# A change to a kernel

A Trainium2 kernel in raw Bass. Each change is traced through the code before it is run; then its result is given, and at the end why.

## The inputs

From the reference program:

~~~python
kernel_name = 'mk_decoder_preln_d1_seqx_r4_2f26c4'
~~~

The reference program's inputs, by name, type and shape:

~~~text
x: float32 [1, 2048, 256]
ctx_1024: float32 [1, 1601, 256]
L0_attn_W_qkv: float32 [256, 768]
L0_attn_b_qkv: float32 [768]
L0_attn_ln_w: float32 [256]
L0_attn_ln_b: float32 [256]
L0_xattn_Wq: float32 [256, 256]
L0_xattn_bq: float32 [256]
L0_xattn_Wk: float32 [256, 256]
L0_xattn_bk: float32 [256]
L0_xattn_Wv: float32 [256, 256]
L0_xattn_bv: float32 [256]
L0_xattn_Wo: float32 [256, 256]
L0_xattn_bo: float32 [256]
L0_ffn_Wq: float32 [256, 256]
L0_ffn_bq: float32 [256]
L0_ffn_Wk: float32 [256, 256]
L0_ffn_bk: float32 [256]
L0_ffn_Wv: float32 [256, 256]
L0_ffn_bv: float32 [256]
L0_ffn_Wo: float32 [256, 256]
L0_ffn_bo: float32 [256]
L0_ffn_router_w: float32 [256, 1]
L0_ffn_router_b: float32 [1]
L0_ffn_W1: float32 [4, 256, 1024]
L0_ffn_b1: float32 [4, 1024]
L0_ffn_W2: float32 [4, 1024, 256]
L0_ffn_b2: float32 [4, 256]
L0_ffn_ln1_g: float32 [256]
L0_ffn_ln1_b: float32 [256]
L0_ffn_ln2_g: float32 [256]
L0_ffn_ln2_b: float32 [256]
~~~

## The kernel

This version passes the check below. Parts that the changes do not touch are left out, as marked.

~~~python
import concourse.bass as bass
from concourse import mybir
from contextlib import ExitStack
def decoder_layer_kernel(nc, io, out):
    fp32, fp16, i32 = mybir.dt.float32, mybir.dt.float16, mybir.dt.int32
    ALU = mybir.AluOpType
    ACT = mybir.ActivationFunctionType
    AX = mybir.AxisListType
    P = 128
    T, C = io["x"].shape[1:]
    S_CTX = io["ctx_1024"].shape[1]
    NT = T // P
    KC = C // P
    GRP = 4
    NG = NT // GRP
    QG = GRP * P
    EPS = 1e-5
    SPAN = 64
    BAND_SCALE = 1.0 / float((C * SPAN) ** 0.5)
    H, D = 16, C // 16
    SLOT = 64
    MROW = 3 * D
    NCT = -(-S_CTX // P)
    CTX_LAST = S_CTX - (NCT - 1) * P
    ctx = ExitStack()
    with ctx:
        def sb(name, shape, dt=fp32):
            return ctx.enter_context(nc.sbuf_tensor(name, shape, dt))
        def sems(*names):
            return {n: ctx.enter_context(nc.semaphore(n)) for n in names}
        x_sb = sb("x_sb", [P, NT, C])
        src_sb = sb("src_sb", [P, NT, C])
# ... lines 33 to 36 left out
        p_arena = sb("p_arena", [P, 4 * 1024])
# ... lines 38 to 42 left out
        ROWS = ["xattn_bq", "xattn_bk", "xattn_bv", "xattn_bo", "ffn_bq", "ffn_bk", "ffn_bv", "ffn_bo",
                "ffn_router_w", "ffn_ln1_g", "ffn_ln1_b", "ffn_ln2_g", "ffn_ln2_b"]
        rows = sb("rows", [P, len(ROWS), C])
        def row(name, n=1):
            i = ROWS.index(name)
            return rows[:, i:i + n, :].rearrange("p n c -> p (n c)")
# ... lines 49 to 55 left out
        E, F = io["L0_ffn_W1"].shape[0], io["L0_ffn_W1"].shape[2]
        FC = F // P
# ... lines 58 to 60 left out
        def carve(arena, at, *shape):
            n = 1
            for k in shape:
                n *= k
            v = arena[:, at:at + n]
            if len(shape) == 2:
                v = v.rearrange("p (a b) -> p a b", b=shape[1])
            if len(shape) == 3:
                v = v.rearrange("p (a b c) -> p a b c", b=shape[1], c=shape[2])
            return v
# ... lines 71 to 79 left out
        xin = carve(p_arena, 0, 2, C)
        xT = carve(p_arena, 512, 2, KC, P)
        s_pair = [ctx.enter_context(nc.psum_tensor(f"s_pair{i}", [P, 1024], fp32)) for i in range(2)]
        singles = [ctx.enter_context(nc.psum_tensor(f"bank{i}", [P, 512], fp32)) for i in range(4, 8)]
        def bank(i):
            return s_pair[i // 2][:, (i % 2) * 512:(i % 2 + 1) * 512] if i < 4 else singles[i - 4][:, :]
# ... lines 86 to 91 left out
        def ticks(eng, n, depth, tick, head=GRP, unroll=GRP):
            loops = (n - head) // unroll
            for t in range(head):
                tick(t, t % unroll)
            with eng.Fori(head // unroll, head // unroll + loops) as g:
                for r in range(unroll):
                    tick(g * unroll + r, r)
            for t in range(head + loops * unroll, n + depth):
                tick(t, t % unroll)
        def tile_at(t, stage, n):
            if isinstance(t, int) and not 0 <= t - stage < n:
                return None
            return t - stage
        def some(t, least=1):
            return not isinstance(t, int) or t >= least
        block = ctx.enter_context(nc.Block())
        def norm_aggr(dve, ring, steps):
            dve.bn_aggr(mean_var[:, ring, :], stat6[:, ring, :]).then_inc(steps, 1)
        def norm_root(act, ring, steps, count, roots):
            act.wait_ge(steps, count + 2)
            act.activation(rstd[:, ring:ring + 1], mean_var[:, ring, 1:2], ACT.Sqrt, bias=eps_col[:, :]).then_inc(roots, 1)
        def norm_apply(dve, i, ring, source, dest, steps, count, roots):
            dve.wait_ge(roots, i + 1)
            dve.reciprocal(rstd[:, ring:ring + 1], rstd[:, ring:ring + 1]).then_inc(steps, 1)
            dve.wait_ge(steps, count + 3)
            dve.tensor_scalar(dest, source, mean_var[:, ring, 0:1], rstd[:, ring:ring + 1],
                              ALU.subtract, ALU.mult).then_inc(steps, 1)
# ... lines 119 to 122 left out
            def tick(t, r):
                if (i := tile_at(t, 3, NT)) is not None:
                    pe.wait_ge(s["band_st"], i + 1)
                    if some(i):
                        pe.wait_ge(s["band_out"], 5 * i)
                    q, prev = (r - 3) % 4, (r - 4) % 4
                    pe.matmul(bank(7)[:, 0:C], band_st[:, q % 2, 0:P], band_v[:, q, :], start=True, stop=False)
                    pe.matmul(bank(7)[:, 0:C], band_st[:, q % 2, P:2 * P], band_v[:, prev, :],
                              start=False, stop=True).then_inc(s["band_av"], 1)
                if (i := tile_at(t, 2, NT)) is not None:
                    pe.wait_ge(s["band_qkv"], 2 * i + 2)
                    if some(i):
                        pe.wait_ge(s["band_st"], i)
                    q, prev = (r - 2) % 4, (r - 3) % 4
                    for part, keys in ((0, q), (1, prev)):
                        for k in range(KC):
                            last = pe.matmul(bank(6)[:, part * P:(part + 1) * P], band_qk[:, keys, KC + k, :],
                                             band_qk[:, q, k, :], start=k == 0, stop=k == KC - 1)
                    last.then_inc(s["band_s"], 1)
                if (i := tile_at(t, 1, NT)) is not None:
                    pe.wait_ge(s["band_xT"], i + 1)
                    if some(i - 1):
                        pe.wait_ge(s["band_qkv"], 2 * (i - 1))
                    q = (r - 1) % 2
                    for f in range(4):
                        for k in range(KC):
                            pe.matmul(bank(2 + q)[:, f * P:(f + 1) * P], w_band[:, k, f * P:(f + 1) * P], xT[:, q, k, :],
                                      start=k == 0, stop=k == KC - 1)
                    for k in range(KC):
                        last = pe.matmul(bank(4 + q)[:, 0:C], xT[:, q, k, :], w_band[:, k, 2 * C:3 * C],
                                         start=k == 0, stop=k == KC - 1)
                    last.then_inc(s["band_qkv_ps"], 1)
                if (i := tile_at(t, 0, NT)) is not None:
                    pe.wait_ge(s["band_ln"], 4 * i + 4)
                    if some(i - 1):
                        pe.wait_ge(s["band_xT"], i - 1)
                    q = r % 2
                    for k in range(KC):
                        last = pe.transpose(bank(q)[:, k * P:(k + 1) * P], xin[:, q, k * P:(k + 1) * P], ident[:, :])
                    last.then_inc(s["band_xT_ps"], 1)
            ticks(pe, NT, 3, tick)
        def band_scalar(act):
            act.wait_ge(s["const"], 1)
            def tick(t, r):
                if (i := tile_at(t, 3, NT)) is not None:
                    norm_root(act, 2 + (r - 3) % 2, s["band_out"], 5 * i, s["band_root"])
                if (i := tile_at(t, 0, NT)) is not None:
                    norm_root(act, r % 2, s["band_ln"], 4 * i, s["band_ln_root"])
                    act.wait_ge(s["band_xT_ps"], i + 1)
                    if some(i - 1):
                        act.wait_ge(s["band_qkv_ps"], i - 1)
                    act.activation(xT[:, r % 2, :, :], bank(r % 2)[:, 0:C].rearrange("p (k t) -> p k t", k=KC),
                                   ACT.Copy).then_inc(s["band_xT"], 1)
            ticks(act, NT, 3, tick)
        def band_vector(dve):
# ... lines 178 to 180 left out
            def tick(t, r):
                if isinstance(t, int) and t == GRP - 1:
                    dve.wait_ge(s["ld_x"], 16)
                o = bank(7)[:, 0:C]
                q3 = (r - 3) % 2
                if (i := tile_at(t, 3, NT)) is not None:
                    dve.wait_ge(s["band_av"], i + 1)
                    dve.bn_stats(stat6[:, 2 + q3, :], o).then_inc(s["band_out"], 1)
                if (i := tile_at(t, 0, NT)) is not None:
                    dve.bn_stats(stat6[:, r % 2, :], x_sb[:, i, :]).then_inc(s["band_ln"], 1)
                    dve.wait_ge(s["band_ln"], 4 * i + 1)
                if (i := tile_at(t, 3, NT)) is not None:
                    dve.wait_ge(s["band_out"], 5 * i + 1)
                if (i := tile_at(t, 2, NT)) is not None:
                    dve.wait_ge(s["band_s"], i + 1)
                    if some(i - 1):
                        dve.wait_ge(s["band_av"], i - 1)
                    dve.tensor_tensor(band_st[:, (r - 2) % 2, :], bank(6)[:, 0:2 * P], band_mask[:, :],
                                      ALU.mult).then_inc(s["band_st"], 1)
                if tile_at(t, 3, NT) is not None:
                    norm_aggr(dve, 2 + q3, s["band_out"])
                if tile_at(t, 0, NT) is not None:
                    norm_aggr(dve, r % 2, s["band_ln"])
                if (i := tile_at(t, 3, NT)) is not None:
                    dve.wait_ge(s["band_out"], 5 * i + 2)
                    ring, c = 2 + q3, 5 * i
                    dve.scalar_tensor_tensor(band_tmp[:, q3, :], o, mean_var[:, ring, 0:1], band_rows[:, 1, :],
                                             ALU.subtract, ALU.mult).then_inc(s["band_out"], 1)
                    dve.wait_ge(s["band_root"], i + 1)
                    dve.reciprocal(rstd[:, ring:ring + 1], rstd[:, ring:ring + 1]).then_inc(s["band_out"], 1)
                    dve.wait_ge(s["band_out"], c + 4)
                    dve.wait_ge(s["band_xb"], i + 1)
                    dve.scalar_tensor_tensor(x_sb[:, i, :], band_tmp[:, q3, :], rstd[:, ring:ring + 1], x_sb[:, i, :],
                                             ALU.mult, ALU.add).then_inc(s["band_out"], 1)
                if (i := tile_at(t, 0, NT)) is not None:
                    if some(i - 1):
                        dve.wait_ge(s["band_xT_ps"], i - 1)
                    norm_apply(dve, i, r % 2, x_sb[:, i, :], xin[:, r % 2, :], s["band_ln"], 4 * i, s["band_ln_root"])
                if (i := tile_at(t, 1, NT)) is not None:
                    q = (r - 1) % 4
                    dve.wait_ge(s["band_qkv_ps"], i + 1)
                    dve.tensor_tensor(band_qk[:, q, :, :], bank(2 + q % 2).rearrange("p (f t) -> p f t", f=4),
                                      bqk_col[:, :].unsqueeze(2).broadcast_to([P, 4, P]), ALU.add).then_inc(s["band_qkv"], 1)
                    dve.tensor_tensor(band_v[:, q, :], bank(4 + q % 2)[:, 0:C], band_rows[:, 0, :],
                                      ALU.add).then_inc(s["band_qkv"], 1)
            ticks(dve, NT, 3, tick)
        def band_gpsimd(pool):
            pool.wait_ge(s["ld_band"], 16 * 5)
            def tick(t, r):
                if (i := tile_at(t, 1, NT)) is not None:
                    pool.wait_ge(s["band_ln"], 4 * i + 4)
                    pool.tensor_tensor(x_sb[:, i, :], x_sb[:, i, :], band_rows[:, 2, :], ALU.add).then_inc(s["band_xb"], 1)
            ticks(pool, NT, 1, tick)
        def weights_tensor(pe):
# ... lines 235 to 243 left out
        def weights_scalar(act):
            for w, dest in enumerate((w_xq[:, :, :], w_xkv[:, :, 0:C], w_xkv[:, :, C:2 * C], w_xo[:, :, :])):
                act.wait_ge(s["xw_ps"], w + 1)
                act.activation(dest, bank(w).rearrange("p (k n) -> p k n", k=KC), ACT.Copy).then_inc(s["xw"], 1)
        HEAD = 6
        qk32 = carve(p_arena, 1024, 2, 2 * C)
# ... lines 250 to 252 left out
        aT = carve(p_arena, 3584, 2, KC, P)
        class Stage:
            def __init__(self, name, tiles, weights, width, bias, has_q, has_kv, front=None, loaded=None, beside=False):
# ... lines 256 to 258 left out
                self.s = {n: ctx.enter_context(nc.semaphore(f"{name}_{n}")) for n in (
# ... lines 260 to 264 left out
            def rows(self, t):
                return CTX_LAST if self.loaded and isinstance(t, int) and t == NCT - 1 else P
        def stage_tensor(pe, st):
            z, f, n = st.s, st.f, st.tiles
            def tick(t, r):
                if (i := tile_at(t, f + 2, n)) is not None:
                    q, m = (r - f - 2) % 2, st.rows(i)
                    pe.wait_ge(z["xT"], i + 1)
                    if some(i - 1):
                        pe.wait_ge(z["split"], i - 1)
                    for at in range(0, st.width, 512):
                        w = min(512, st.width - at)
                        dest = bank(st.proj_banks[q]) if at == 0 else bank(5 + 2 * q)
                        for k in range(KC):
                            last = pe.matmul(dest[0:m, 0:w], st.xT[:, q, k, 0:m], st.weights[:, k, at:at + w],
                                             start=k == 0, stop=k == KC - 1)
                    last.then_inc(z["proj"], 1)
                if (i := tile_at(t, f + 1, n)) is not None:
                    q, m = (r - f - 1) % 2, st.rows(i)
                    if st.loaded:
                        pe.wait_ge(z[f"in{q}"], 16 * half(i, r - f - 1) + 16)
                    else:
                        pe.wait_ge(z["ln"], 4 * i + 4)
                    if some(i):
                        pe.wait_ge(z["xT"], i)
                    for k in range(KC):
                        last = pe.transpose(bank(st.xT_bank)[:, k * P:k * P + m], st.xin[0:m, q, k * P:(k + 1) * P], ident[0:m, 0:m])
                    last.then_inc(z["xT_ps"], 1)
                if st.front and (i := tile_at(t, 1, n)) is not None:
                    pe.wait_ge(z["aT"], i + 1)
                    if some(i):
                        pe.wait_ge(z["res"], i)
                    for k in range(KC):
                        last = pe.matmul(bank(1)[:, 0:C], aT[:, (r - 1) % 2, k, :], st.front[:, k, :],
                                         start=k == 0, stop=k == KC - 1)
                    last.then_inc(z["o_ps"], 1)
                if st.front and (i := tile_at(t, 0, n)) is not None:
                    pe.wait_ge(z["at"], i + 1)
                    if some(i):
                        pe.wait_ge(z["aT"], i)
                    for k in range(KC):
                        last = pe.transpose(bank(0)[:, k * P:(k + 1) * P], at_in[:, r % 2, k * P:(k + 1) * P], ident[:, :])
                    last.then_inc(z["aT_ps"], 1)
                if st.has_kv and (i := tile_at(t, f + 3, n)) is not None:
                    q, m = (r - f - 3) % 2, st.rows(i)
                    pe.wait_ge(z["split"], i + 1)
                    pe.wait_ge(z["copy"], i + 1)
                    if some(i):
                        pe.wait_ge(z["kop"], i)
                    for pair in range(H // 2):
                        last = pe.transpose(bank(6).bitcast(fp16)[:, pair * P:pair * P + m],
                                            k_tok[0:m, q, 2 * pair:2 * pair + 2, :].rearrange("p h s -> p (h s)"),
                                            ident16[0:m, 0:m])
                    last.then_inc(z["kT"], 1)
            return tick
        def stage_scalar(act, st):
            z, f, n = st.s, st.f, st.tiles
            def tick(t, r):
                if (i := tile_at(t, f + 1, n)) is not None:
                    q, m = (r - f - 1) % 2, st.rows(i)
                    act.wait_ge(z["xT_ps"], i + 1)
                    if some(i - 1):
                        act.wait_ge(z["proj"], i - 1)
                    act.activation(st.xT[:, q, :, 0:m], bank(st.xT_bank)[:, 0:C].rearrange("p (k t) -> p k t", k=KC)[:, :, 0:m],
                                   ACT.Copy).then_inc(z["xT"], 1)
                if st.front and (i := tile_at(t, f + 1, n)) is not None:
                    act.activation(src_sb[:, i, :], st.xin[:, (r - f - 1) % 2, :], ACT.Copy).then_inc(z["kept"], 1)
                if st.front and (i := tile_at(t, 0, n)) is not None:
                    act.wait_ge(z["aT_ps"], i + 1)
                    if some(i - 1):
                        act.wait_ge(z["o_ps"], i - 1)
                    act.activation(aT[:, r % 2, :, :], bank(0)[:, 0:C].rearrange("p (k t) -> p k t", k=KC),
                                   ACT.Copy).then_inc(z["aT"], 1)
                if (i := tile_at(t, f + 2, n)) is not None:
                    q, m = (r - f - 2) % 2, st.rows(i)
                    act.wait_ge(z["hi"], i + 1)
                    if st.has_q:
                        last = act.activation(q_tok[0:m, i, :, D:2 * D], q_tok[0:m, i, :, 0:D], ACT.Copy)
                    if st.has_kv:
                        last = act.activation(k_tok[0:m, q, :, 2 * D:3 * D], k_tok[0:m, q, :, 0:D], ACT.Copy)
                    last.then_inc(z["copy"], 1)
                if not st.loaded and (i := tile_at(t, f, n)) is not None:
                    norm_root(act, (r - f) % 2, z["ln"], 4 * i, z["root"])
                if st.has_kv and (i := tile_at(t, f + 3, n)) is not None:
                    m = st.rows(i)
                    act.wait_ge(z["kT"], i + 1)
                    act.activation(k_op[:, :, bass.ds(i * P, m)],
                                   bank(6).bitcast(fp16).rearrange("p (h t) -> p h t", t=P)[:, :, 0:m],
                                   ACT.Copy).then_inc(z["kop"], 1)
            return tick
        def stage_vector(dve, st):
# ... lines 356 to 358 left out
            def tick(t, r):
                i, b = tile_at(t, f + 2, n), None if st.loaded else tile_at(t, f, n)
                if i is not None:
                    q, m = (r - f - 2) % 2, st.rows(i)
                    dve.wait_ge(z["proj"], i + 1)
                    dve.tensor_tensor(st.qk[0:m, q, 0:first], bank(st.proj_banks[q])[0:m, 0:first], row(st.bias, first // C)[0:m, :],
                                      ALU.add).then_inc(z["sum"], 1)
                if st.front and b is not None:
                    dve.wait_ge(z["o_ps"], b + 1)
                    dve.wait_ge(z["res_bias"], b + 1)
                    dve.tensor_tensor(x_sb[:, b, :], bank(1)[:, 0:C], x_sb[:, b, :], ALU.add).then_inc(z["res"], 1)
                    dve.wait_ge(z["res"], b + 1)
                if i is not None and st.has_kv:
                    v_ps = bank(5 + 2 * q)[0:m, 0:C] if first == 2 * C else bank(st.proj_banks[q])[0:m, C:2 * C]
                    dve.tensor_tensor(v_aug[0:m, i, :, 0:D], v_ps.rearrange("p (h d) -> p h d", h=H),
                                      row(st.bias, 3)[0:m, first:first + C].rearrange("p (h d) -> p h d", h=H)
                                      if st.has_q else row(st.bias, 2)[0:m, C:2 * C].rearrange("p (h d) -> p h d", h=H),
                                      ALU.add)
                if b is not None:
                    dve.bn_stats(stat6[:, (r - f) % 2, :], x_sb[:, b, :]).then_inc(z["ln"], 1)
                    dve.wait_ge(z["ln"], 4 * b + 1)
                if i is not None:
                    dve.wait_ge(z["sum"], i + 1)
                    parts = []
                    if st.has_q:
                        parts.append((q_tok[0:m, i, :, :], 2 * D, st.qk[0:m, q, 0:C].rearrange("p (h d) -> p h d", h=H)))
                    if st.has_kv:
                        if some(i - 1):
                            dve.wait_ge(z["kT"], i - 1)
                        parts.append((k_tok[0:m, q, :, :], D, st.qk[0:m, q, ck:ck + C].rearrange("p (h d) -> p h d", h=H)))
                    for op, _, full in parts:
                        last = dve.tensor_copy(op[:, :, 0:D], full)
                    last.then_inc(z["hi"], 1)
                    dve.wait_ge(z["hi"], i + 1)
                    for op, lo, full in parts:
                        last = dve.tensor_tensor(op[:, :, lo:lo + D], full, op[:, :, 0:D], ALU.subtract)
                    last.then_inc(z["split"], 1)
                if not st.loaded and (i := tile_at(t, f, n)) is not None:
                    norm_aggr(dve, (r - f) % 2, z["ln"])
                    if some(i - 1):
                        dve.wait_ge(z["xT_ps"], i - 1)
                        if st.front:
                            dve.wait_ge(z["kept"], i - 1)
                    norm_apply(dve, i, (r - f) % 2, x_sb[:, i, :], st.xin[:, (r - f) % 2, :], z["ln"], 4 * i, z["root"])
            return tick
        def stage_gpsimd(pool, st):
            z, f, n = st.s, st.f, st.tiles
            def tick(t, r):
                if st.front and (i := tile_at(t, 0, n)) is not None:
                    if some(i - 1):
                        pool.wait_ge(z["aT_ps"], i - 1)
                    pool.tensor_tensor(x_sb[:, i, :], x_sb[:, i, :], row("xattn_bo"), ALU.add).then_inc(z["res_bias"], 1)
                    pool.tensor_copy(at_in[:, r % 2, :], attn_tok[:, i, :]).then_inc(z["at"], 1)
            ticks(pool, n, f + 3, tick, HEAD, 2)
        def half(i, r):
            return i // 2 if isinstance(i, int) else (i - r % 2) // 2
        def stage_sync(sp, st):
            z, n = st.s, st.tiles
            def tick(t, r):
                m = st.rows(t)
                if some(t - 1):
                    sp.wait_ge(z["xT_ps"], t - 1)
                sp.dma_start(xin[0:m, r % 2, :], st.loaded[bass.ds(t * P, m), :]).then_inc(z[f"in{r % 2}"], 16)
            ticks(sp, n, 0, tick, HEAD, 2)
        ctx_kv = Stage("ctx", NCT, w_xkv, 2 * C, "xattn_bk", has_q=False, has_kv=True, loaded=io["ctx_1024"][0])
        cross_q = Stage("xq", NT, w_xq, C, "xattn_bq", has_q=True, has_kv=False, beside=True)
        self_qkv = Stage("self", NT, w_fqkv, 3 * C, "ffn_bq", has_q=True, has_kv=True, front=w_xo)
        def run_stage(eng, tick_of, st):
            ticks(eng, st.tiles, st.f + 3, tick_of(eng, st), HEAD, 2)
        def run_beside(eng, tick_of, a, b):
            tick_a, tick_b = tick_of(eng, a), tick_of(eng, b)
            def tick(t, r):
                tick_a(t, r)
                tick_b(t, r)
            ticks(eng, a.tiles, b.tiles - a.tiles + 3, tick, HEAD, 2)
        JOBS = NG * H // 2
        AHEAD = 8
        UNITS = 16
        SCALE = float(D) ** -0.5
# ... lines 438 to 446 left out
        class Attention:
            def __init__(self, name, keys):
# ... lines 449 to 452 left out
                self.s = {n: ctx.enter_context(nc.semaphore(f"{name}_{n}")) for n in (
# ... lines 454 to 457 left out
            def builds_at(self, h):
                return {1: ("qa", 2 * h + 3), self.first_ends + 1: ("qb", 2 * h + 2),
                        self.first_ends + 3: ("qa", 2 * h + 4), self.second_ends + 1: ("qb", 2 * h + 3)}
            def maxima_at(self, h, kt, quarter=None):
                first, last = (4 * kt, 4 * kt + 4) if quarter is None else (4 * kt + quarter, 4 * kt + quarter + 1)
                total = 2 * 2 * UNITS
                return [(2 * h + 2 + i // (2 * UNITS), i // 2 % UNITS, i % 2)
                        for i in range(AHEAD + total * first // (4 * self.n), AHEAD + total * last // (4 * self.n))]
            def unit_at(self, h, kt, head):
                return 4 * (self.n * h + kt) + head
        def max_bank_of(r, u, j):
            return max_bank[(2 * UNITS * r + 2 * u + j) % 3]
        def build_count(kind, n):
            if isinstance(n, int) and (kind, n) in (("qa", 0), ("qb", JOBS - 1)):
                return 1 if n == 0 else 2 * JOBS
            return 2 * n if kind == "qa" else 2 * n + 3
        def exists(n):
            return not isinstance(n, int) or n < JOBS
        def steps(eng, step):
            step(0, 0)
            with eng.Fori(0, NG - 1) as g:
                for h in range(1, 4):
                    step(g, h)
                step(g + 1, 0)
            for h in range(1, 4):
                last = step(NG - 1, h)
            return last
        def before(g, h):
            return (g, h - 1) if h else None if isinstance(g, int) and g == 0 else (g - 1, 3)
        FIRST_BUILDS = [("qa", 0), ("qa", 1), ("qb", 0), ("qa", 2), ("qb", 1)]
        def attention_tensor(pe, at):
            z = at.s
            def build(kind, g, r):
                n, pair, tile0 = 8 * g + r, r % 8, 4 * g + 4 * (r // 8)
                if kind == "qb":
                    pe.wait_ge(z["job"], n + 1)
                for q in range(GRP):
                    last = pe.matmul(misc[:, q * P:(q + 1) * P], q_op[:, tile0 + q, pair * P:(pair + 1) * P], ident16[:, :],
                                     start=True, stop=True)
                last.then_inc(z["q_ps"], 1)
# ... lines 498 to 530 left out
            def turn_sums(g, h):
                pe.wait_ge(z["o_sb"], 4 * g + h + 1)
                for q in range(GRP):
                    last = pe.transpose(misc[:, q * P:(q + 1) * P], o_sb[:, q * P:(q + 1) * P], ident[:, :])
                last.then_inc(z["oT"], 1)
# ... lines 536 to 577 left out
        def attention_scalar(act, at):
            z = at.s
            def read_build(kind, g, r):
                act.wait_ge(z["q_ps"], build_count(kind, 8 * g + r))
                if kind == "qa":
                    for j in range(2):
                        rows = slice(SLOT * j, SLOT * (j + 1))
                        last = act.activation(q_max[j][rows, r % 2, :], misc[rows, :], ACT.Copy)
                else:
                    last = act.activation(q_exp[:, (r // 2) % 2, r % 2, :], misc, ACT.Copy)
                last.then_inc(z["q_op"], 1)
            def read_sums(g, h):
                act.wait_ge(z["pv"], at.n * (4 * g + h + 1))
                act.activation(o_sb[:, :], o_bank, ACT.Copy).then_inc(z["o_sb"], 1)
            for kind, r in FIRST_BUILDS:
                read_build(kind, 0, r)
            def step(g, h):
                it, last_step = 4 * g + h, before(g, h)
                for kt, m in at.tiles:
                    for head in range(4):
                        k = at.unit_at(h, kt, head)
                        act.wait_ge(z["score"], 4 * at.n * 4 * g + k + 1)
                        if head == 0 and (kt >= 2 or last_step):
                            act.wait_ge(z["pv"], at.n * it + kt - 1)
                        act.activation(prob[0:m, k % 8, :], score_bank[k % 3][0:m, :], ACT.Exp, scale=SCALE).then_inc(z["exp"], 1)
                    if kt in at.builds_at(h):
                        kind, r = at.builds_at(h)[kt]
                        if exists(8 * g + r):
                            read_build(kind, g, r)
                    if kt == 0 and last_step:
                        read_sums(*last_step)
            steps(act, step)
            read_sums(NG - 1, 3)
        def attention_vector(dve, at):
            z = at.s
            dve.memset(rden[:, :], 1.0).then_inc(z["out"], 1)
            def maxima(g, r, u, j):
                n, (_, width) = 8 * g + r, at.chunks[u % 4]
                dve.wait_ge(z["max_ps"], 2 * (UNITS * n + u) + j + 1)
                dve.tensor_reduce(neg_max[:, r % 2, u // 4, j, u % 4:u % 4 + 1], max_bank_of(r, u, j)[:, 0:width], AX.X, ALU.max,
                                  negate=True).then_inc(z["max"], 1)
                if u == UNITS - 1 and j == 1:
                    dve.wait_ge(z["max"], 2 * UNITS * (n + 1))
                    dve.tensor_reduce(q_tok[:, bass.ds(4 * g + 4 * (r // 8), GRP), 2 * (r % 8):2 * (r % 8) + 2, MROW],
                                      neg_max[:, r % 2, :, :, :], AX.X, ALU.min).then_inc(z["job"], 1)
            def result(g, h):
                it = 4 * g + h
                sums = misc.rearrange("p (q h d) -> p q h d", q=GRP, h=4)
                dve.wait_ge(z["oT"], it + 1)
                dve.reciprocal(rden[:, :].rearrange("p (q h) -> p q h", h=4), sums[:, :, :, D]).then_inc(z["recip"], 1)
                dve.wait_ge(z["recip"], it + 1)
                dve.tensor_tensor(attn_tok[:, bass.ds(4 * g, GRP), h * 4 * D:(h + 1) * 4 * D].rearrange("p q (h d) -> p q h d", h=4),
                                  sums[:, :, :, 0:D],
                                  rden[:, :].rearrange("p (q h) -> p q h", h=4).unsqueeze(3).broadcast_to([P, GRP, 4, D]),
                                  ALU.mult).then_inc(z["out"], 1)
            for r in range(3):
                for u in range(UNITS if r < 2 else AHEAD // 2):
                    for j in range(2):
                        maxima(0, r, u, j)
            def step(g, h):
                last_step = before(g, h)
                for kt, _ in at.tiles:
                    for r, u, j in at.maxima_at(h, kt):
                        if exists(8 * g + r):
                            maxima(g, r, u, j)
                    if kt == 2 and last_step:
                        result(*last_step)
            steps(dve, step)
            result(NG - 1, 3)
        cross = Attention("cross", S_CTX)
        selfa = Attention("selfa", T)
        post = sems(*("post_" + n for n in ("at", "bias", "aT_ps", "aT", "o_ps", "ln", "root", "norm", "apply", "product", "key")))
        post_sum = band_tmp
        product = xin[:, 0, :]
        key = carve(p_arena, 1024, NT)
        def post_gpsimd(pool):
            pool.wait_ge(selfa.s["out"], 4 * NG + 1)
            def tick(t, r):
                if (i := tile_at(t, 0, NT)) is not None:
                    if some(i - 1):
                        pool.wait_ge(post["post_aT_ps"], i - 1)
                    pool.tensor_tensor(src_sb[:, i, :], src_sb[:, i, :], row("ffn_bo"), ALU.add).then_inc(post["post_bias"], 1)
                    pool.tensor_copy(at_in[:, r % 2, :], attn_tok[:, i, :]).then_inc(post["post_at"], 1)
            ticks(pool, NT, 2, tick, HEAD, 2)
        def post_tensor(pe):
            z = post
            def tick(t, r):
                if (i := tile_at(t, 0, NT)) is not None:
                    pe.wait_ge(z["post_at"], i + 1)
                    if some(i):
                        pe.wait_ge(z["post_aT"], i)
                    for k in range(KC):
                        last = pe.transpose(bank(0)[:, k * P:(k + 1) * P], at_in[:, r % 2, k * P:(k + 1) * P], ident[:, :])
                    last.then_inc(z["post_aT_ps"], 1)
                if (i := tile_at(t, 1, NT)) is not None:
                    pe.wait_ge(z["post_aT"], i + 1)
                    if some(i - 1):
                        pe.wait_ge(z["post_ln"], 3 * (i - 1) - 2)
                    for k in range(KC):
                        last = pe.matmul(bank(1 + (r - 1) % 2)[:, 0:C], aT[:, (r - 1) % 2, k, :], w_fo[:, k, :], start=k == 0, stop=k == KC - 1)
                    last.then_inc(z["post_o_ps"], 1)
            ticks(pe, NT, 2, tick, HEAD, 2)
        def post_scalar(act):
            z = post
            def tick(t, r):
                if (i := tile_at(t, 0, NT)) is not None:
                    act.wait_ge(z["post_aT_ps"], i + 1)
                    if some(i - 1):
                        act.wait_ge(z["post_o_ps"], i - 1)
                    act.activation(aT[:, r % 2, :, :], bank(0)[:, 0:C].rearrange("p (k t) -> p k t", k=KC),
                                   ACT.Copy).then_inc(z["post_aT"], 1)
                if (i := tile_at(t, 1, NT)) is not None:
                    q = (r - 1) % 2
                    act.wait_ge(z["post_ln"], 3 * i + 3)
                    act.activation(rstd[:, q:q + 1], mean_var[:, q, 1:2], ACT.Sqrt, bias=eps_col[:, :]).then_inc(z["post_root"], 1)
            ticks(act, NT, 2, tick, HEAD, 2)
        def post_vector(dve):
            z = post
            def tick(t, r):
                i, b = tile_at(t, 1, NT), tile_at(t, 2, NT)
                q, p = (r - 1) % 2, (r - 2) % 2
                if i is not None:
                    if some(i - 1):
                        dve.wait_ge(z["post_norm"], i - 1)
                    dve.wait_ge(z["post_o_ps"], i + 1)
                    dve.wait_ge(z["post_bias"], i + 1)
                    dve.tensor_tensor(post_sum[:, q, :], bank(1 + q)[:, 0:C], src_sb[:, i, :], ALU.add).then_inc(z["post_ln"], 1)
                if b is not None:
                    dve.wait_ge(z["post_root"], b + 1)
                    dve.reciprocal(rstd[:, p:p + 1], rstd[:, p:p + 1]).then_inc(z["post_apply"], 1)
                    dve.scalar_tensor_tensor(post_sum[:, p, :], post_sum[:, p, :], mean_var[:, p, 0:1], row("ffn_ln1_g"),
                                             ALU.subtract, ALU.mult).then_inc(z["post_apply"], 1)
                if i is not None:
                    dve.wait_ge(z["post_ln"], 3 * i + 1)
                    dve.bn_stats(stat6[:, q, :], post_sum[:, q, :]).then_inc(z["post_ln"], 1)
                if b is not None:
                    dve.wait_ge(z["post_apply"], 2 * b + 2)
                    dve.scalar_tensor_tensor(src_sb[:, b, :], post_sum[:, p, :], rstd[:, p:p + 1], row("ffn_ln1_b"),
                                             ALU.mult, ALU.add).then_inc(z["post_norm"], 1)
                    if i is not None:
                        dve.wait_ge(z["post_ln"], 3 * i + 2)
                    if some(b):
                        dve.wait_ge(z["post_key"], b)
                    dve.wait_ge(z["post_norm"], b + 1)
                    dve.tensor_tensor(product, src_sb[:, b, :], row("ffn_router_w"), ALU.mult).then_inc(z["post_product"], 1)
                elif i is not None:
                    dve.wait_ge(z["post_ln"], 3 * i + 2)
                if i is not None:
                    dve.bn_aggr(mean_var[:, q, :], stat6[:, q, :]).then_inc(z["post_ln"], 1)
                if b is not None:
                    dve.wait_ge(z["post_product"], b + 1)
                    dve.tensor_reduce(key[:, bass.ds(b, 1)], product, AX.X, ALU.add).then_inc(z["post_key"], 1)
            ticks(dve, NT, 2, tick, HEAD, 2)
        moe = sems(*("moe_" + n for n in ("weights", "consts", "const_f", "route", "rank_ps", "count_ps", "token_ps",
                                          "rows_stored", "in0", "in1", "res0", "res1", "xT_ps", "xT", "w1", "w2", "b1", "h_ps", "relu",
                                          "y_ps", "kept", "apply", "stored0", "stored1", "ln", "root", "xb")))
        NS = NT + E - 1
        x_rows = nc.dram_tensor("x_rows", [T, C], fp32).ap()
        res_rows = nc.dram_tensor("res_rows", [T, C], fp32).ap()
        w1_sb = k_op[:, :, :].rearrange("p a b -> p (a b)").bitcast(fp32)
        w2_sb = v_aug[:, :, :, :].rearrange("p t h d -> p (t h d)")
        WIDE = KC * F
        w1_use = carve(q_arena, 0, KC, F)
        w2_use = carve(q_arena, WIDE, FC, C)
        hidden = carve(q_arena, 2 * WIDE, 2, FC, P)
        xs_in = carve(q_arena, 2 * WIDE + 2 * F, 2, C)
        xsT = carve(q_arena, 2 * WIDE + 2 * F + 2 * C, 2, KC, P)
        y_out = carve(q_arena, 2 * WIDE + 2 * F + 4 * C, 2, C)
        b2_rows = w_fqkv[:, :, :].rearrange("p k n -> p (k n)")[:, 0:E * C]
        x_kept = carve(q_arena, 2 * WIDE + 2 * F + 6 * C, 2, C)
# ... lines 748 to 750 left out
        def small(*shape):
            n = 1
            for k in shape:
                n *= k
            cut[0] += n
            return carve(p_arena, cut[0] - n, *shape)
# ... lines 757 to 762 left out
        after, slot_f = small(NS, E), small(NS)
# ... lines 764 to 774 left out
        def moe_sync(sp):
            z = moe
            def by_tile(rows):
                return rows.rearrange("(t p) c -> p t c", p=P)
# ... lines 779 to 786 left out
            for g in range(NG):
                sp.wait_ge(post["post_norm"], GRP * (g + 1))
                sp.dma_start(by_tile(x_rows)[:, GRP * g:GRP * (g + 1), :], src_sb[:, GRP * g:GRP * (g + 1), :]).then_inc(z["moe_rows_stored"], 16)
            sp.wait_ge(z["moe_stored0"], 16 * (NS - NS // 2))
            sp.wait_ge(z["moe_stored1"], 16 * (NS // 2))
        def moe_constants(pool):
# ... lines 793 to 798 left out
            pool.affine_select(out=before_token, in_=before_token, compare_op=ALU.is_ge, fill=0.0, base=-1,
                               pattern=[[1, P]], channel_multiplier=-1).then_inc(z["moe_consts"], 1)
            pool.wait_ge(self_qkv.s["ln"], 4 * NT)
            pool.tensor_tensor(x_sb[:, :, :], x_sb[:, :, :], row("ffn_ln2_b").unsqueeze(1).broadcast_to([P, NT, C]),
                               ALU.add).then_inc(moe["moe_xb"], 1)
        def moe_gpsimd(pool):
            z = moe
# ... lines 806 to 841 left out
            def tick(t, r):
                if (i := tile_at(t, 2, NS)) is not None:
                    q = (r - 2) % 2
                    pe.wait_ge(z["moe_xT"], i + 1)
                    pe.wait_ge(z["moe_w1"], i + 1)
                    if some(i - 1):
                        pe.wait_ge(z["moe_relu"], FC * (i - 1))
                    for c in range(FC):
                        for k in range(KC):
                            last = pe.matmul(bank(2 * q + c // 4)[:, (c % 4) * P:(c % 4 + 1) * P], w1_use[:, k, c * P:(c + 1) * P],
                                             xsT[:, q, k, :], start=k == 0, stop=k == KC - 1)
                        last.then_inc(z["moe_h_ps"], 1)
                if (i := tile_at(t, 1, NS)) is not None:
                    q = (r - 1) % 2
                    pe.wait_ge(z[f"moe_in{q}"], 16 * half(i, r - 1) + 16)
                    if some(i - 1):
                        pe.wait_ge(z["moe_xT"], i - 1)
                    for k in range(KC):
                        last = pe.transpose(bank(4 + 3 * q)[:, k * P:(k + 1) * P], xs_in[:, q, k * P:(k + 1) * P], ident[:, :])
                    last.then_inc(z["moe_xT_ps"], 1)
                if (i := tile_at(t, 3, NS)) is not None:
                    q = (r - 3) % 2
                    pe.wait_ge(z["moe_relu"], FC * (i + 1))
                    pe.wait_ge(z["moe_w2"], i + 1)
                    if some(i - 1):
                        pe.wait_ge(z["moe_ln"], 3 * (i - 1) - 2)
                    for c in range(FC):
                        last = pe.matmul(bank(5 + q)[:, 0:C], hidden[:, q, c, :], w2_use[:, c, :], start=c == 0, stop=c == FC - 1)
                    last.then_inc(z["moe_y_ps"], 1)
            ticks(pe, NS, 3, tick, HEAD, 2)
        def moe_scalar(act):
            z = moe
            act.wait_ge(z["moe_weights"], 16 * 3)
            act.wait_ge(s["ld_small"], 16 * 2)
            act.wait_ge(z["moe_route"], ROUTED)
            def tick(t, r):
                if (i := tile_at(t, 1, NS)) is not None:
                    e = act.value_load(slot_expert[0:1, bass.ds(i, 1)], min_val=0, max_val=E - 1)
                if (i := tile_at(t, 2, NS)) is not None:
                    q = (r - 2) % 2
                    act.wait_ge(z["moe_b1"], i + 1)
                    for c in range(FC):
                        if c % 4 == 0:
                            act.wait_ge(z["moe_h_ps"], FC * i + c + 4)
                        act.activation(hidden[:, q, c, :], bank(2 * q + c // 4)[:, (c % 4) * P:(c % 4 + 1) * P], ACT.Relu,
                                       bias=b1_use[:, c:c + 1]).then_inc(z["moe_relu"], 1)
                if (i := tile_at(t, 1, NS)) is not None:
                    act.activation(w1_use.rearrange("p k f -> p (k f)"), w1_sb[:, bass.ds(e * WIDE, WIDE)], ACT.Copy).then_inc(z["moe_w1"], 1)
                    if some(i):
                        act.wait_ge(z["moe_relu"], FC * i)
                    act.activation(b1_use[:, :], b1_col[:, :, :].rearrange("p e c -> p (e c)")[:, bass.ds(e * FC, FC)],
                                   ACT.Copy).then_inc(z["moe_b1"], 1)
                if (i := tile_at(t, 3, NS)) is not None:
                    q = (r - 3) % 2
                    act.wait_ge(z["moe_ln"], 3 * i + 3)
                    act.activation(rstd[:, q:q + 1], mean_var[:, q, 1:2], ACT.Sqrt, bias=eps_col[:, :]).then_inc(z["moe_root"], 1)
            ticks(act, NS, 3, tick, HEAD, 2)
        ROUTED, CHOSEN, ONE_HOT = 35, 9, 26
        def moe_vector(dve):
# ... lines 901 to 960 left out
            dve.wait_ge(z["moe_route"], 23 + E)
            dve.tensor_reduce(slot_f, after[:, :, 1:E], AX.X, ALU.add).then_inc(z["moe_route"], 1)
            dve.wait_ge(z["moe_route"], 24 + E)
            dve.tensor_copy(slot_expert, slot_f).then_inc(z["moe_route"], 1)
            dve.wait_ge(z["moe_token_ps"], 1)
            dve.tensor_scalar(empty, token_ps, 0.0, float(T + 1), ALU.is_equal, ALU.mult).then_inc(z["moe_route"], 1)
            dve.wait_ge(z["moe_route"], 26 + E)
            dve.tensor_tensor(token_f, token_ps, empty, ALU.add).then_inc(z["moe_route"], 1)
            dve.wait_ge(z["moe_route"], 27 + E)
            dve.tensor_scalar(gather_f, token_f, -1.0, float(T - 1), ALU.add, ALU.min).then_inc(z["moe_route"], 1)
            dve.tensor_scalar(token_f, token_f, -1.0, None, ALU.add).then_inc(z["moe_route"], 1)
            dve.wait_ge(z["moe_route"], 28 + E)
            dve.tensor_copy(gather_row, gather_f).then_inc(z["moe_route"], 1)
# ... lines 974 to 977 left out
            def tick(t, r):
                expert_of = {}
                for stage in (1, 2):
                    if (i := tile_at(t, stage, NS)) is not None:
                        expert_of[stage] = dve.value_load(slot_expert[0:1, bass.ds(i, 1)], min_val=0, max_val=E - 1)
                if (i := tile_at(t, 1, NS)) is not None:
                    dve.wait_ge(z["moe_xT_ps"], i + 1)
                    dve.tensor_copy(xsT[:, (r - 1) % 2, :, :], bank(4 + 3 * ((r - 1) % 2))[:, 0:C].rearrange("p (k t) -> p k t", k=KC)).then_inc(z["moe_xT"], 1)
                if (i := tile_at(t, 4, NS)) is not None:
                    q = r % 2
                    dve.wait_ge(z["moe_root"], i + 1)
                    dve.reciprocal(rstd[:, q:q + 1], rstd[:, q:q + 1]).then_inc(z["moe_apply"], 1)
                    dve.scalar_tensor_tensor(y_out[:, q, :], y_out[:, q, :], mean_var[:, q, 0:1], row("ffn_ln2_g"),
                                             ALU.subtract, ALU.mult).then_inc(z["moe_apply"], 1)
                    dve.wait_ge(z["moe_apply"], 3 * i + 2)
                    dve.wait_ge(z[f"moe_res{q}"], 16 * half(i, r) + 16)
                    dve.scalar_tensor_tensor(y_out[:, q, :], y_out[:, q, :], rstd[:, q:q + 1], res_in[:, q, :],
                                             ALU.mult, ALU.add).then_inc(z["moe_apply"], 1)
                if (i := tile_at(t, 3, NS)) is not None:
                    q = (r - 3) % 2
                    dve.wait_ge(z["moe_y_ps"], i + 1)
                    dve.wait_ge(z["moe_kept"], i + 1)
                    if some(i - 1):
                        dve.wait_ge(z[f"moe_stored{q}"], 16 * half(i - 2, r - 3) + 16)
                    dve.tensor_tensor(y_out[:, q, :], bank(5 + q)[:, 0:C], x_kept[:, q, :], ALU.add).then_inc(z["moe_ln"], 1)
                    dve.wait_ge(z["moe_ln"], 3 * i + 1)
                    dve.bn_stats(stat6[:, q, :], y_out[:, q, :]).then_inc(z["moe_ln"], 1)
                    dve.wait_ge(z["moe_ln"], 3 * i + 2)
                if (b := tile_at(t, 1, NS)) is not None:
                    dve.tensor_tensor(x_kept[:, (r - 1) % 2, :], xs_in[:, (r - 1) % 2, :], b2_rows[:, bass.ds(expert_of[1] * C, C)],
                                      ALU.add).then_inc(z["moe_kept"], 1)
                if i is not None:
                    dve.bn_aggr(mean_var[:, q, :], stat6[:, q, :]).then_inc(z["moe_ln"], 1)
                if (i := tile_at(t, 2, NS)) is not None:
                    dve.tensor_copy(w2_use.rearrange("p c n -> p (c n)"), w2_sb[:, bass.ds(expert_of[2] * WIDE, WIDE)]).then_inc(z["moe_w2"], 1)
            ticks(dve, NS, 4, tick, HEAD, 2)
        @block.sync
        def _(sp):
# ... lines 1016 to 1025 left out
            for n in ROWS:
                v = io["L0_" + n]
                v = v.rearrange("c o -> (c o)") if len(v.shape) == 2 else v
                sp.dma_start(row(n), v.partition_broadcast(P)).then_inc(s["ld_rows"], 16)
            sp.dma_start(b1_col[:, :, :], io["L0_ffn_b1"].rearrange("e (c p) -> p e c", p=P),
                         allow_slow_non_contiguous=True).then_inc(s["ld_small"], 16)
# ... lines 1032 to 1097 left out
            pe.wait_ge(s["k_const"], 8)
            pe.wait_ge(s["ld_fw"], 16 * 4)
            run_stage(pe, stage_tensor, self_qkv)
            pe.wait_ge(self_qkv.s["split"], NT)
            pe.wait_ge(self_qkv.s["copy"], NT)
            pe.wait_ge(self_qkv.s["kop"], NT)
            pe.wait_ge(s["q_const"], 4)
            attention_tensor(pe, selfa)
            pe.wait_ge(selfa.s["out"], 4 * NG + 1)
            post_tensor(pe)
            moe_tensor(pe)
        @block.scalar
        def _(act):
            band_scalar(act)
            weights_scalar(act)
            run_beside(act, stage_scalar, ctx_kv, cross_q)
            attention_scalar(act, cross)
            run_stage(act, stage_scalar, self_qkv)
            attention_scalar(act, selfa)
            post_scalar(act)
            moe_scalar(act)
        @block.vector
        def _(dve):
            band_vector(dve)
            dve.wait_ge(s["ld_rows"], 16 * len(ROWS))
            dve.wait_ge(s["xw_ps"], 4)
            run_beside(dve, stage_vector, ctx_kv, cross_q)
            attention_vector(dve, cross)
            run_stage(dve, stage_vector, self_qkv)
            attention_vector(dve, selfa)
            post_vector(dve)
            moe_vector(dve)
_NAMES = ["x", "ctx_1024"] + ["L0_attn_" + n for n in ("W_qkv", "b_qkv", "ln_w", "ln_b")] + \
    ["L0_xattn_" + n for n in ("Wq", "bq", "Wk", "bk", "Wv", "bv", "Wo", "bo")] + \
    ["L0_ffn_" + n for n in ("Wq", "bq", "Wk", "bk", "Wv", "bv", "Wo", "bo", "router_w", "router_b",
                             "W1", "b1", "W2", "b2", "ln1_g", "ln1_b", "ln2_g", "ln2_b")]
def kernel(**inputs):
# ... lines 1135 to 1140 left out
    for name in _NAMES:
        a = _np.ascontiguousarray(inputs[name])
        arrays[f"in_{name}"] = a
        io[name] = nc.dram_tensor(f"in_{name}", a.shape, _mybir.dt.from_np(a.dtype), kind="ExternalInput").ap()
    x = arrays["in_x"]
    out = nc.dram_tensor("out_x", x.shape, _mybir.dt.from_np(x.dtype), kind="ExternalOutput").ap()
# ... lines 1147 to 1150 left out
~~~

## The check

Each version is built for the chip and then run in the instruction-level simulator with its race detector on. The run must end, and the outputs must be finite and agree with the reference within bounds. A version can fail by a data race, a semaphore race, a deadlock, NaN or inf, wrong values, a read of memory that it has not written, or a refusal by the build. The simulator fills memory that was never written with NaN and refuses most reads of bytes that still belong to an earlier tile.

## Change 1, to the kernel above

~~~diff
--- before.py
+++ after.py
@@ -327,8 +327,6 @@
                         act.wait_ge(z["proj"], i - 1)
                     act.activation(st.xT[:, q, :, 0:m], bank(st.xT_bank)[:, 0:C].rearrange("p (k t) -> p k t", k=KC)[:, :, 0:m],
                                    ACT.Copy).then_inc(z["xT"], 1)
-                if st.front and (i := tile_at(t, f + 1, n)) is not None:
-                    act.activation(src_sb[:, i, :], st.xin[:, (r - f - 1) % 2, :], ACT.Copy).then_inc(z["kept"], 1)
                 if st.front and (i := tile_at(t, 0, n)) is not None:
                     act.wait_ge(z["aT_ps"], i + 1)
                     if some(i - 1):
@@ -409,6 +407,9 @@
                         pool.wait_ge(z["aT_ps"], i - 1)
                     pool.tensor_tensor(x_sb[:, i, :], x_sb[:, i, :], row("xattn_bo"), ALU.add).then_inc(z["res_bias"], 1)
                     pool.tensor_copy(at_in[:, r % 2, :], attn_tok[:, i, :]).then_inc(z["at"], 1)
+                if st.front and (i := tile_at(t, f + 1, n)) is not None:
+                    pool.wait_ge(z["ln"], 4 * i + 4)
+                    pool.tensor_tensor(src_sb[:, i, :], st.xin[:, (r - f - 1) % 2, :], row("ffn_bo"), ALU.add).then_inc(z["kept"], 1)
             ticks(pool, n, f + 3, tick, HEAD, 2)
         def half(i, r):
             return i // 2 if isinstance(i, int) else (i - r % 2) // 2
@@ -646,9 +647,9 @@
             result(NG - 1, 3)
         cross = Attention("cross", S_CTX)
         selfa = Attention("selfa", T)
-        post = sems(*("post_" + n for n in ("at", "bias", "aT_ps", "aT", "o_ps", "ln", "root", "norm", "apply", "product", "key")))
+        post = sems(*("post_" + n for n in ("at", "aT_ps", "aT", "o_ps", "ln", "root", "norm", "apply", "product", "key")))
         post_sum = band_tmp
-        product = xin[:, 0, :]
+        product = xin
         key = carve(p_arena, 1024, NT)
         def post_gpsimd(pool):
             pool.wait_ge(selfa.s["out"], 4 * NG + 1)
@@ -656,8 +657,12 @@
                 if (i := tile_at(t, 0, NT)) is not None:
                     if some(i - 1):
                         pool.wait_ge(post["post_aT_ps"], i - 1)
-                    pool.tensor_tensor(src_sb[:, i, :], src_sb[:, i, :], row("ffn_bo"), ALU.add).then_inc(post["post_bias"], 1)
                     pool.tensor_copy(at_in[:, r % 2, :], attn_tok[:, i, :]).then_inc(post["post_at"], 1)
+                if (i := tile_at(t, 2, NT)) is not None:
+                    pool.wait_ge(post["post_norm"], i + 1)
+                    if some(i - 1):
+                        pool.wait_ge(post["post_key"], i - 1)
+                    pool.tensor_tensor(product[:, (r - 2) % 2, :], src_sb[:, i, :], row("ffn_router_w"), ALU.mult).then_inc(post["post_product"], 1)
             ticks(pool, NT, 2, tick, HEAD, 2)
         def post_tensor(pe):
             z = post
@@ -690,7 +695,11 @@
                     q = (r - 1) % 2
                     act.wait_ge(z["post_ln"], 3 * i + 3)
                     act.activation(rstd[:, q:q + 1], mean_var[:, q, 1:2], ACT.Sqrt, bias=eps_col[:, :]).then_inc(z["post_root"], 1)
-            ticks(act, NT, 2, tick, HEAD, 2)
+                if (i := tile_at(t, 3, NT)) is not None:
+                    act.wait_ge(z["post_product"], i + 1)
+                    act.activation(product[:, (r - 3) % 2, :], product[:, (r - 3) % 2, :], ACT.Copy,
+                                   accum_out=key[:, bass.ds(i, 1)]).then_inc(z["post_key"], 1)
+            ticks(act, NT, 3, tick, HEAD, 2)
         def post_vector(dve):
             z = post
             def tick(t, r):
@@ -700,7 +709,6 @@
                     if some(i - 1):
                         dve.wait_ge(z["post_norm"], i - 1)
                     dve.wait_ge(z["post_o_ps"], i + 1)
-                    dve.wait_ge(z["post_bias"], i + 1)
                     dve.tensor_tensor(post_sum[:, q, :], bank(1 + q)[:, 0:C], src_sb[:, i, :], ALU.add).then_inc(z["post_ln"], 1)
                 if b is not None:
                     dve.wait_ge(z["post_root"], b + 1)
@@ -711,22 +719,15 @@
                     dve.wait_ge(z["post_ln"], 3 * i + 1)
                     dve.bn_stats(stat6[:, q, :], post_sum[:, q, :]).then_inc(z["post_ln"], 1)
                 if b is not None:
+                    if i is not None:
+                        dve.wait_ge(z["post_ln"], 3 * i + 2)
                     dve.wait_ge(z["post_apply"], 2 * b + 2)
                     dve.scalar_tensor_tensor(src_sb[:, b, :], post_sum[:, p, :], rstd[:, p:p + 1], row("ffn_ln1_b"),
                                              ALU.mult, ALU.add).then_inc(z["post_norm"], 1)
-                    if i is not None:
-                        dve.wait_ge(z["post_ln"], 3 * i + 2)
-                    if some(b):
-                        dve.wait_ge(z["post_key"], b)
-                    dve.wait_ge(z["post_norm"], b + 1)
-                    dve.tensor_tensor(product, src_sb[:, b, :], row("ffn_router_w"), ALU.mult).then_inc(z["post_product"], 1)
                 elif i is not None:
                     dve.wait_ge(z["post_ln"], 3 * i + 2)
                 if i is not None:
                     dve.bn_aggr(mean_var[:, q, :], stat6[:, q, :]).then_inc(z["post_ln"], 1)
-                if b is not None:
-                    dve.wait_ge(z["post_product"], b + 1)
-                    dve.tensor_reduce(key[:, bass.ds(b, 1)], product, AX.X, ALU.add).then_inc(z["post_key"], 1)
             ticks(dve, NT, 2, tick, HEAD, 2)
         moe = sems(*("moe_" + n for n in ("weights", "consts", "const_f", "route", "rank_ps", "count_ps", "token_ps",
                                           "rows_stored", "in0", "in1", "res0", "res1", "xT_ps", "xT", "w1", "w2", "b1", "h_ps", "relu",
~~~

### Trace

1. Hunks in order.
 - `stage_scalar`: drops the Activation copy `src_sb[:, i, :]` from `st.xin`, which incremented `kept`.
 - `stage_gpsimd`: adds, at stage f+1, a wait on `z["ln"]`, then `src_sb = st.xin + row("ffn_bo")`, incrementing `kept`.
 - `post`: the semaphore `post_bias` goes; `product` becomes both slots of `xin` (`p_arena` columns 0 to 2C).
 - `post_gpsimd`: the bias add goes; at stage 2 it adds the product with `row("ffn_router_w")`.
 - `post_scalar`: at stage 3 it adds an in-place Copy of product with `accum_out` into `key`; depth is 3.
 - `post_vector`: the `post_bias` wait, the product, the reduction and their waits go; the wait on `post_ln` 3i+2 moves up.

2. Are the post loops indexed properly? `ticks` uses head 6 and unroll 2. At t=3, r=1, so Activation has i=0 and slot (1-3)%2=0; Pool at t=2, r=0 used slot 0 for i=0. In the loop at t=6: Pool i=4, slot 0; Activation i=3, slot (0-3)%2=1. The tail reaches t=NT+1 for Pool (i=NT-1) and t=NT+2 for Activation (i=NT-1). Slots agree.

3. Is a product slot overwritten early? Pool for tile 2 waits `post_key` >= 1, so tile 0 has been reduced. For tile i it waits i-1, which covers tile i-2. Activation waits `post_product` >= i+1. The read of `src_sb` waits `post_norm` >= i+1. Closed by `pool.wait_ge(post["post_key"], i - 1)`.

4. Can the post stage stall? Take t=8. Pool issues `post_at` for tile 8, then needs norm of tile 6 and key of tile 4. Norm 6 is in Vector's tick 8, which also needs `post_o_ps` 8 for tile 7, whose `post_at` came at Pool's tick 7. Key 4 is in Activation's tick 7; it needs aT_ps 8, sqrt input of tile 6 (Vector's tick 7) and product 4 (Pool's tick 6). Every edge goes to an earlier tick or an earlier place in Pool's tick 8. At the end, Activation's tick NT+2 needs product NT-1 from Pool's tick NT+1. No cycle.

5. What do the removed Vector waits leave open? `post_sum` slot q is rewritten for tile i after `post_norm` >= i-1, which covers norm i-2. `bn_aggr` still follows `post_ln` >= 3i+2. The sqrt of tile i writes `rstd` after `post_ln` 3i+3, later than the wait that confirmed norm i-2. These stay ordered.

6. Is `src_sb` complete before Vector's post add without `post_bias`? `post_o_ps` i+1 depends on `post_aT`, then `post_aT_ps`, then Pool's `post_at`. Each Q7 core reaches that copy only after finishing its share of the earlier kept instructions, and the Trainium skill (GPSIMD Engine Reference) says the instruction completes when all eight cores are done. The chain therefore covers the writes, and the value still contains `ffn_bo` once.

7. Operands: the Pool additions read and write only SBUF fp32. The Copy is in place over an identical pattern; `accum_out` is one fp32 column. `key`'s reader is in the omitted part of `moe_vector`; the old same-engine reduction already needed a completion wait there, but the line is unseen. The summing order of the key changes only by fp32 rounding.

8. Does the new Pool work in the self stage stall? Pool at tick t adds `res_bias` and `at` for tile t before waiting for the `ln` of tile t-f-1. Vector normalised that tile in tick t-1, needing o_ps and `res_bias` of the same tile, both earlier. Vector in tick t needs `kept` >= t-f-1, thus tile t-f-2, from Pool's tick t-1. No cycle. `row("ffn_bo")` is loaded under the same `ld_rows` as the `row("xattn_bo")` already read there.

9. Who reuses `xin` after the self stage? Within the stage, Vector waits `dve.wait_ge(z["kept"], i - 1)`. Its last trip has i=NT-1 and thus waits NT-2, covering tiles 0 to NT-3. Reads of tiles NT-2 and NT-1 are never waited for by this line. Formerly those reads were Activation's own, before `attention_scalar(act, selfa)` in its queue.

10. Which bytes does that attention write? `act.activation(prob[0:m, k % 8, :], ..., ACT.Exp` writes eight slots of 512 columns. `prob` meets `v_aug` in the value matmul; `w2_sb` is taken from `v_aug` without a bitcast for fp32 weights, so fp32 is the evident dtype. 8 * 512 = 4096 columns, exactly `sb("p_arena", [P, 4 * 1024])`. The definition of `prob` is left out, but name and size point to the arena. Its slot 0, columns 0 to 511, would be the two `xin` slots, as `xT` starts at 512 with `xin = carve(p_arena, 0, 2, C)`, so C is at most 256.

11. Does anything order Pool's last kept reads before the first exp? Activation runs the first builds on `q_ps`, then waits `score` >= 1 and writes slot 0. Tensor enters that attention after `split`, `copy` and `kop` reach NT, plus `q_const` >= 4. The first three are incremented by Vector and Activation: `split` follows the projection of tile NT-1, which needs `xT`, `xT_ps` and `ln`, never `kept`. Vector's maxima depend on Tensor alone. Pool's final add depends on `ln` 4*NT, but nothing printed depends on it before `post_at`, which itself follows `selfa.s["out"]`.

12. Could `q_const` supply the order? Its increments are in omitted lines; if Pool raised it after the self stage, the edge would exist. The printed lines give no such place. Timing separates the two accesses by many instructions, but a race detector asks for a semaphore path.

13. Weighing. The post pipeline, the bias fold and the Copy with accumulator hold up. style aside, the remaining exposure is Pool's read of `xin` tiles NT-2 and NT-1 against Activation's exp into the same arena: the one `kept` wait stops at NT-2. The forecast is a data race at the start of self attention, with doubt resting on the unseen placement of `prob` and on `q_const`.

Verdict before the run: it fails with a data race (chance of passing: 36 in 100).

### Result

The version failed with a data race.

~~~text
RaceCondition: Single-core race (core 0)
WRITE(p_arena) without proper synchronization with prior op READ(p_arena) which is Pool instruction #90, but this WRITE is only synchronized with Pool instructions through #89.
Prior Instruction I-338 :  PL TensorTensor wait:S[self_ln]>=60 out=[dt.float32@src_sb_set+3584:[[4096, 128], [1, 256]]] in=[dt.float32@p_arena_set:[[4096, 128], [1, 256]], dt.float32@rows_set+1792:[[3328, 128], [1, 256]]] op=AluOpType.add  update:S[self_kept]++1
Current Instruction I-13898 : ACT Activation wait:S[selfa_score]>=1 out=[dt.float32@p_arena_set:[[4096, 128], [1, 512]]] in=[dt.float32@s_pair0_set:[[1024, 128], [1, 512]], 0, 0.25, 0] func=ActivationFunctionType.Exp  update:S[selfa_exp]++1
~~~

## Trying a fix

Steps 9 to 11 found it. `self_ln` >= 60 and `src_sb` offset 3584 make Pool's I-338 tile 14 = NT-2. Activation's I-13898, waiting only `selfa_score` >= 1, writes `p_arena` columns 0 to 511, covering tile 15's slot too. `self_kept` must reach NT before Activation enters that attention.

~~~diff
--- before.py
+++ after.py
@@ -1115,4 +1115,5 @@
             attention_scalar(act, cross)
             run_stage(act, stage_scalar, self_qkv)
+            act.wait_ge(self_qkv.s["kept"], NT)
             attention_scalar(act, selfa)
             post_scalar(act)
~~~

`kept` rises once per tile, so NT counts the reads of tiles 14 and 15, and every exp follows the wait in Activation's queue. No stall is visible: Pool's last adds need `ln` 4*NT, for which Activation has already issued its square roots. The remaining risk lies in what the race hid: the left-out reader of `key`, now written by Activation, and the accumulator's behaviour. These leave moderate doubt. Chance of passing: 77 in 100.

The patched version passed the check.

The run confirms that `act.wait_ge(self_qkv.s["kept"], NT)` closes the race under the check; the patched version was not run on a chip. It cures the fault: the forecast's "every exp" holds for the self attention only, the cross attention's having run earlier. Activation's first builds can no longer overlap Pool's last two adds. A wait beside Tensor's `split`, `copy` and `kop` waits would also order the first Exp.

## Why change 1 failed

The rule is the message's: a write must be ordered by semaphores after another engine's earlier read of the same bytes. Before the change Activation did both the copy out of `xin` and the Exp, and Tensor's waits for Activation's later `copy` and `kop` increments, ahead of the first score, covered that copy.

The Trainium skill's architecture overview calls unsynced concurrent access to the same memory a real hazard. A late read would put results of the Exp, plus `ffn_bo`, into `src_sb`; whether a chip would hit it was not tried.

The trace in hindsight. The forecast of a data race was right, and steps 9 to 11 decided it.

Step 11 is false in one detail: it says that `split` of tile NT-1 needs `ln` but "never `kept`". The last `ln` increment of tile 15 comes after Vector's wait for `kept` >= 14, so `split` does depend on `kept`, though only for tiles 0 to 13, and the conclusion stands. Step 4 is false in its "Every edge goes to an earlier tick": some edges stay within one tick, as from Pool's product of tile 6 in tick 8 to Vector's norm 6 in tick 8. There is still no cycle.

Step 10 rested on a guess, because the definition of `prob` is left out; the message confirms fp32 and offset 0 for the first slot, and gives C=256. Step 12's doubt is settled too: whatever raises `q_const` did not order Pool's read before the first Exp. Step 7's reader of `key` stays unseen, though the patched version passed the check.

To carry over. When a read moves to another engine, find the next writer of those bytes, including other names carved from the same arena. Whether it runs on the old engine or on a third, the waits that covered the old read may not cover the moved one. In both cases, count whether a chain of waits covers every read, the last trips' included.
